# A change to a kernel

A Trainium2 kernel in raw Bass. Each change is traced through the code before it is run; then its result is given, and at the end why.

## The inputs

From the reference program:

~~~python
kernel_name = 'mk_lm_tower_d1_tok_ids512_r4_62af30'
~~~

The reference program's inputs, by name, type and shape:

~~~text
x: int32 [8, 512]
L0_tok_W: float32 [128, 50257]
L0_attn_P: float32 [8, 128, 128]
L0_attn_Q: float32 [8, 128, 128]
L0_attn_gamma: float32 [128]
L0_attn_beta: float32 [128]
L0_attn_W1: float32 [256, 128]
L0_attn_b1: float32 [256]
L0_attn_W2: float32 [128, 256]
L0_attn_b2: float32 [128]
L0_attn_Wp: float32 [128, 128]
L0_attn_bp: float32 [128]
L0_ffn_gate_w: float32 [64, 128]
L0_ffn_w1: float32 [64, 128, 64]
L0_ffn_w3: float32 [64, 128, 64]
L0_ffn_w2: float32 [64, 64, 128]
L0_ffn_sw1: float32 [128, 128]
L0_ffn_sw3: float32 [128, 128]
L0_ffn_sw2: float32 [128, 128]
~~~

## The kernel

This version passes the check below. Parts that the changes do not touch are left out, as marked.

~~~python
from contextlib import ExitStack
import concourse.bass as bass
from concourse import mybir
from concourse.alu_op_type import AluOpType as ALU
ACT = mybir.ActivationFunctionType
AXES = mybir.AxisListType
F32 = mybir.dt.float32
F32R = mybir.dt.float32r
BF16 = mybir.dt.bfloat16
I32 = mybir.dt.int32
U32 = mybir.dt.uint32
P = 128
TOP_K = 2
CAP = 256
# ... lines 15 to 17 left out
DROPPED = 1 << 20
HEADS = 8
GROUPS = 8
FRONT = [f"Q{_h}" for _h in range(HEADS)] + ["SC0", "X", "SC1", "SC2"]
# ... lines 22 to 33 left out
def front_before(i, name):
    if name == "T1":
        i = i - 1
    at = FRONT.index(name)
    if at >= FRONT_BANKS:
        return i * NF + (at - FRONT_BANKS + 2)
    last = max(k for k in range(NF) if k % FRONT_BANKS == at)
    return i * NF + (last + 2 - NF)
LAST_BATCH = 7
BACK = {
    "Y": (0, "W1b", -1), "T4": (0, "Y", 1), "W1b": (0, "T4", -1),
    "T2": (1, "WP", -1), "T3": (1, "T2", 0), "C": (1, "T3", 1), "WP": (1, "C", -1),
    "G": (2, "W2", 0), "W1a": (2, "G", -1), "W2": (2, "W1a", 0),
}
LAST_BEFORE = {"T4": ("W1b", 0), "C": ("WP", 0)}
def back_bank(name):
    return FRONT_BANKS + BACK[name][0]
def tower(nc, ids, embed, pT, qT, gamma, beta, w1T, b1, w2T, b2, wpT, bp, gateT, ew13, ew2, sw1, sw3, sw2, out):
    NB, S, D = out.shape
    C = S // P
    TILES = NB * C
    H = qT.shape[1]
    E = gateT.shape[1]
    EH = ew2.shape[1]
    PAIRS = E // 2
    SLOTS = E * CAP
    HG = H // 2
    SCORE_SCALE = 1.0 / (H * float(D) ** 0.5)
    assert NB == LAST_BATCH + 1 and D == P and C == 4 and H == HEADS and H * C // HG == GROUPS and CAP == 2 * P and EH == P // 2
# ... lines 63 to 72 left out
    with ctx:
        def sb(name, shape, dt=F32):
            return ctx.enter_context(nc.sbuf_tensor(name, shape, dt))
        def sem(name):
            return ctx.enter_context(nc.semaphore(name))
        identity = sb("identity", [P, P])
        upper = sb("upper", [P, P], BF16)
        ones = sb("ones", [P, P], BF16)
        expert_iota = sb("expert_iota", [P, E])
# ... lines 82 to 92 left out
        gate_sb = sb("gate_sb", [P, E])
        sw1_sb, sw3_sb, sw2_sb = sb("sw1_sb", [P, D]), sb("sw3_sb", [P, D]), sb("sw2_sb", [P, D])
        stream = sb("stream", [P, TILES, D])
        pair_slot = sb("pair_slot", [P, NB, TOP_K * C], I32)
        pair_weight = sb("pair_weight", [P, NB, TOP_K * C])
# ... lines 98 to 117 left out
        xf, xf_send = sb("xf", [P, C, D]), sb("xf_send", [P, C, D])
        xft, xft_all = sb("xft", [P, S]), sb("xft_all", [P, NB, S])
        scores = sb("scores", [P, C, E])
        top8, index8 = sb("top8", [P, C, 8]), sb("index8", [P, C, 8], U32)
        index2 = sb("index2", [P, TOP_K, C])
        chosen = sb("chosen", [P, TOP_K, C, E])
        chosen_pos = sb("chosen_pos", [P, TOP_K, C, E])
        either = sb("either", [P, C, E], BF16)
        seen, seen_new = sb("seen", [P, E], BF16), sb("seen_new", [P, E])
        pos = sb("pos", [P, TOP_K, C])
        kept = sb("kept", [P, TOP_K, C])
        pos_in = sb("pos_in", [P, TOP_K, C])
        slot_f = sb("slot_f", [P, TOP_K, C])
        slot_drop = sb("slot_drop", [P, TOP_K, C])
        slot_out = sb("slot_out", [P, TOP_K * C], I32)
        top_sum, top_inv = sb("top_sum", [P, C]), sb("top_inv", [P, C])
        weight = sb("weight", [P, TOP_K, C])
# ... lines 135 to 137 left out
        slot_now = [sb(f"slot_now{k}", [P, TOP_K * C], I32) for k in range(2)]
        y_got = [raw_q, raw_p]
        with ExitStack() as attention:
            def shared_sb(name, shape):
                return attention.enter_context(nc.sbuf_tensor(name, shape, F32R))
# ... lines 143 to 152 left out
        banks = [ctx.enter_context(nc.psum_tensor(f"bank{k}", [P, S], F32)) for k in range(8)]
# ... lines 154 to 177 left out
        full = {n: sem(f"{n}_full") for n in BACK}
        free = {n: sem(f"{n}_free") for n in BACK}
# ... lines 180 to 182 left out
        ln3_rstd, ln3_shift, xf_ready = sem("ln3_rstd"), sem("ln3_shift"), sem("xf_ready")
        top_found, index_found, index_float = sem("top_found"), sem("index_found"), sem("index_float")
        chosen_made, either_made = sem("chosen_made"), sem("either_made")
        seen_sum, seen_made = sem("seen_sum"), sem("seen_made")
        pos_made, kept_made, slot_made = sem("pos_made"), sem("kept_made"), sem("slot_made")
        slots_kept = sem("slots_kept")
        slots_ready, send_ready, rows_sent = sem("slots_ready"), sem("send_ready"), sem("rows_sent")
        weight_step, weight_ready = sem("weight_step"), sem("weight_ready")
        xft_ready = sem("xft_ready")
# ... lines 192 to 197 left out
        y_stored = [sem(f"y_stored{k}") for k in range(PLACES)]
        s1_full, s3_full, s2_full = sem("shared1_full"), sem("shared3_full"), sem("shared2_full")
        shared_silu_ready, shared_hidden_ready, shared_added = sem("shared_silu_ready"), sem("shared_hidden_ready"), sem("shared_added")
        slot_copied = sem("slot_copied")
        y_landed = [[sem(f"y_landed{k}_{c}") for c in range(TOP_K * C)] for k in range(2)]
        pair_added, tiles_done = sem("pair_added"), sem("tiles_done")
        out_stored = sem("out_stored")
        SMALL = 11
        block = ctx.enter_context(nc.Block())
        def wait(eng, s, value):
            if not (isinstance(value, int) and value <= 0):
# ... lines 209 to 214 stand in the diff
        def _(sp):
            sp.dma_start(ids_sb[:], ids).then_inc(w_ids, 16)
            sp.dma_start(raw_q[:], qT).then_inc(w_q, 16)
            sp.dma_start(bp_sb[:], bp.broadcast_to([P, D])).then_inc(w_bp, 16)
            sp.dma_start(raw_p[:], pT).then_inc(w_p, 16)
            for dst, src in ((gamma_sb[:], gamma), (beta_sb[:], beta), (b1_sb[:], b1), (b2_sb[:], b2),
                             (w1_sb[:], w1T), (w2_sb[:], w2T), (wp_sb[:], wpT), (gate_sb[:], gateT),
                             (sw1_sb[:], sw1), (sw3_sb[:], sw3), (sw2_sb[:], sw2)):
                sp.dma_start(dst, src).then_inc(w_small, 16)
            sp.wait_ge(zero_made, 1)
            sp.wait_ge(emb_landed, 16 * C * 3)
            with sp.Fori(0, NZ) as z:
                sp.dma_start(xbuf_z[bass.ds(z, 1)].rearrange("z p n -> p (z n)"), zeros[:].rearrange("p h d -> p (h d)")).then_inc(zero_filled, 16)
            sp.wait_ge(full["Y"], NB)
            sp.wait_ge(rows_sent, 16 * TOP_K * C * (NB - 2))
            sp.dma_start(w13_all[:], ew13.rearrange("q p e f -> p q e f")).then_inc(expert_weights, 16)
            sp.dma_start(w2_all[0:EH], ew2.rearrange("q f e d -> f q e d")).then_inc(expert_weights, 16)
            def load_rows(q, k):
                wait(sp, rows_t_full, q - (PLACES - 1))
                sp.dma_start(rows[k][:], xbuf_v[bass.ds(q, 1)].rearrange("q p e n -> p (q e) n")).then_inc(rows_landed[k], 16)
            sp.wait_ge(rows_sent, 16 * TILES * TOP_K)
# ... lines 236 to 240 left out
            with sp.Fori(0, NB) as i:
                sp.wait_ge(tiles_done, i + 1)
                sp.dma_start(out_v[bass.ds(i, 1)].rearrange("b p c d -> p (b c) d"), stream[:, tile_slice(i), :]).then_inc(out_stored, 16)
            sp.wait_ge(out_stored, 16 * NB)
        @block.gpsimd
        def _(pool):
            pool.memset(identity[:], 0.0).then_inc(const_step, 1)
            pool.memset(upper[:], 1.0).then_inc(const_step, 1)
            pool.memset(ones[:], 1.0).then_inc(const_made, 1)
            pool.memset(minus_half[:], -0.5).then_inc(const_made, 1)
            pool.memset(seen[:], 0.0).then_inc(const_made, 1)
            pool.iota(expert_iota[:], pattern=[[1, E]], base=0, channel_multiplier=0,
# ... lines 253 to 256 left out
            pool.affine_select(out=upper[:], in_=upper[:], compare_op=ALU.is_gt, fill=0.0,
                               base=0, pattern=[[1, P]], channel_multiplier=-1).then_inc(const_made, 1)
            def gather(i, c):
# ... lines 260 to 265 left out
                pool.indirect_dma_start(
                    out=gathered[:, c, :], out_offset=None, in_=embed,
                    in_offset=bass.IndirectOffsetOnAxis(ap=ids_now[:, c:c + 1], axis=0)).then_inc(emb_landed, 16)
# ... lines 269 to 271 left out
            def begin_stream(i):
                pool.wait_ge(emb_masked, i * C + C)
                pool.tensor_tensor(stream[:, tile_slice(i), :], emb[:],
                                   bp_sb[:].unsqueeze(1).broadcast_to([P, C, D]), ALU.add).then_inc(stream_begun, 1)
            def x_low(i):
                pool.wait_ge(x_hi_ready, i + 1)
                pool.tensor_tensor(x_lo[:], xn[:], x_hi[:].bitcast(F32), ALU.subtract).then_inc(x_split, 1)
            def state_low(i):
                pool.wait_ge(state_hi, i + 1)
                pool.tensor_tensor(st_lo[:], state[:], st_hi[:].bitcast(F32), ALU.subtract).then_inc(state_split, 1)
            def mask(i, k):
                pool.wait_ge(front_free, front_count(i, f"SC{k}"))
                carried(pool)
                pool.affine_select(out=sc_hi[:, k % 4], in_=sc_hi[:, k % 4].bitcast(F32), compare_op=ALU.is_ge,
# ... lines 286 to 295 stand in the diff
                    in_=xf_send[:, m % C, :], in_offset=None,
                    bounds_check=SLOTS - 1, oob_is_err=False).then_inc(rows_sent, 16)
            def batch(i, more, behind, routed):
                for c in range(C):
                    if c == 2 and behind:
                        inverse_deviation(rstd2, var2, ln2_var, ln2_rstd, i)
                    if more:
                        gather(i + 1, c)
                for k in range(GROUPS):
                    mask(i, k)
# ... lines 306 to 311 left out
                if routed:
                    for m in range(4):
                        dispatch(i - 1, m)
# ... lines 315 to 318 left out
                if routed:
                    for m in range(4, TOP_K * C):
                        dispatch(i - 1, m)
# ... lines 322 to 329 left out
            pool.wait_ge(q_lo_made, 1)
            pool.memset(zeros[:], 0.0).then_inc(zero_made, 1)
            batch(1, True, True, False)
            pool.wait_ge(zero_filled, 16 * NZ)
            batch(2, True, True, True)
            with pool.Fori(3, NB - 1) as i:
                batch(i, True, True, True)
            batch(NB - 1, False, True, True)
            inverse_deviation(rstd2, var2, ln2_var, ln2_rstd, NB)
            for m in range(TOP_K * C):
# ... lines 340 to 347 stand in the diff
                                   w13_hi[k][:].bitcast(F32), ALU.subtract).then_inc(w13_split, 1)
            for k in range(PLACES):
                w13_low(k, k)
            with pool.Fori(1, PAIRS // PLACES) as g:
                for k in range(PLACES):
                    w13_low(g * PLACES + k, k)
            def copy_slots(i, k):
                wait(pool, tiles_done, i - 1)
                pool.tensor_copy(slot_now[k][:], pair_slot[:, bass.ds(i, 1), :].rearrange("p b m -> p (b m)")).then_inc(slot_copied, 1)
            def fetch(i, k, more=True):
                pool.wait_ge(slot_copied, i + 1)
                carried(pool)
                for m in range(TOP_K * C):
                    if m == 6 and more:
                        copy_slots(i + 1, 1 - k)
                    pool.indirect_dma_start(
                        out=y_got[k][:, m, :], out_offset=None, in_=ybuf,
                        in_offset=bass.IndirectOffsetOnAxis(ap=slot_now[k][:, m:m + 1], axis=0)).then_inc(y_landed[k][m], 16)
            pool.wait_ge(slots_kept, NB)
# ... lines 367 to 377 left out
        def _(act):
            act.preload_act_table(ACT.Sigmoid)
            def embed_in(i):
# ... lines 381 to 383 left out
                for c in range(C):
                    act.activation(emb[:, c, :], gathered[:, c, :], ACT.Copy,
                                   scale=not_pad[:, bass.ds(i * C + c, 1)]).then_inc(emb_masked, 1)
# ... lines 387 to 392 left out
            def x_high(i):
# ... lines 394 to 396 left out
                act.copy(x_hi[:], xn[:]).then_inc(x_hi_ready, 1)
            def leading(i, name, dst, scale=1.0):
                b = banks[front_bank(name)]
                act.wait_ge(front_full, front_count(i, name))
                src = b[:] if len(dst.shape) == 2 else b[:].rearrange("p (a b) -> p a b", b=P)
                act.activation(dst, src, ACT.Copy, scale=scale).then_inc(front_hi, 1)
            def keep_xt(i):
                wait(act, free["Y"], i)
                act.copy(xt[:], banks[front_bank("T1")][:]).then_inc(xt_ready, 1)
            def ln_mid_apply(n):
                act.wait_ge(ln2_shift, n)
                for c in range(C):
                    op = act.activation(z0[:, c, :], banks[back_bank("T2")][:, c * D:(c + 1) * D], ACT.Identity,
                                        scale=rstd2[:, c:c + 1], bias=shift2[:, c:c + 1])
                op.then_inc(free["T2"], 1)
            def gamma_beta(n):
                act.wait_ge(full["T3"], n)
                act.activation(zt[:], banks[back_bank("T3")][:], ACT.Identity, bias=beta_sb[:], scale=gamma_sb[:]).then_inc(free["T3"], 1)
            def relu(n, j):
# ... lines 416 to 440 stand in the diff
                    k = int(name[-1]) if name != "X" else 0
                    if name == "T1":
                        if more:
                            leading(i + 1, "T1", xt_hi[:])
                    elif name.startswith("Q"):
                        leading(i, name, qz_hi[:, k, :], SCORE_SCALE)
# ... lines 447 to 453 stand in the diff
                        leading(i, name, sc_hi[:, k % 4])
                        if name == "SC0" and behind:
                            ln_mid_apply(i)
                        if name == "SC2":
                            act.wait_ge(state_step, i * 3 + 3)
                            act.copy(st_hi[:], state[:]).then_inc(state_hi, 1)
                            if behind:
                                gamma_beta(i)
                        if name == "SC3" and not behind:
                            act.wait_ge(w_p, 16)
                            act.copy(p_hi[:], raw_p[:]).then_inc(p_hi_made, 1)
# ... lines 465 to 468 left out
                        if name == "SC6" and routed:
                            send_copy(i - 1)
# ... lines 471 to 479 left out
                if behind:
                    ln_last_apply(i, i - 1)
            act.wait_ge(w_q, 16)
            act.copy(q_hi[:], raw_q[:]).then_inc(q_hi_made, 1)
            act.wait_ge(pad_made, 1)
            embed_in(0)
            normalise(0)
            leading(0, "T1", xt_hi[:])
            x_high(0)
            batch(0, True, False, False)
            act.wait_ge(w_small, 16 * SMALL)
            batch(1, True, True, False)
            batch(2, True, True, True)
# ... lines 493 to 509 stand in the diff
                act.copy(rows_t_hi[k], banks[k % 2][:]).then_inc(rows_t_hi_ready, 1)
            def silu_of(q, k):
                act.wait_ge(gu_full, q + 1)
                wait(act, hidden_ready, q - 1)
                act.activation(silu[k % 2][EH:P, :], banks[2 + k][0:EH, :], ACT.Silu).then_inc(silu_ready, 1)
            def y_out(q, k):
                act.wait_ge(y_full, q + 1)
                wait(act, y_stored[k], q * (16 // PLACES) - k * (16 // PLACES))
                act.activation(y_sb[k][:].rearrange("p e n -> p (e n)"), banks[6 + k % 2][:], ACT.Copy).then_inc(y_ready, 1)
            def y_store(q, k):
                act.wait_ge(y_ready, q + 1)
                act.dma_start(ybuf_v[bass.ds(q, 1)].rearrange("q p e n -> p (q e) n"), y_sb[k][:]).then_inc(y_stored[k], 16)
# ... lines 522 to 541 left out
            def shared_gate(i):
                act.wait_ge(s1_full, i + 1)
                wait(act, shared_hidden_ready, i)
                act.activation(shared_silu[:].rearrange("p c d -> p (c d)"), banks[0][:], ACT.Silu).then_inc(shared_silu_ready, 1)
# ... lines 546 to 549 left out
        def _(dve):
            dve.wait_ge(w_ids, 16)
            dve.tensor_scalar(not_pad[:], ids_sb[:], float(PADDING_IDX), None, ALU.not_equal).then_inc(pad_made, 1)
            dve.sem_inc(seen_made, 1)
            def mean_var(stats, mv, var, source, s_stats, s_mean, s_var, n):
# ... lines 555 to 562 left out
                dve.tensor_scalar(var[:], mv[:, :, 1], LN_EPS, None, ALU.add).then_inc(s_var, 1)
            def shift(out_ap, mv, rstd, rstd_ready, ready, n):
                dve.wait_ge(rstd_ready, n)
                dve.scalar_tensor_tensor(out_ap[:], mv[:, :, 0], -1.0, rstd[:], ALU.mult, ALU.mult).then_inc(ready, 1)
# ... lines 567 to 569 left out
            def rest(i, name, hi, lo, scale=1.0):
                b = banks[front_bank(name)]
                count = front_count(i, name)
                after_x = FRONT.index(name) > FRONT.index("X")
# ... lines 574 to 578 left out
                src = b[:] if len(hi.shape) == 2 else b[:].rearrange("p (a b) -> p a b", b=P)
                dve.scalar_tensor_tensor(lo, src, scale, hi.bitcast(F32), ALU.mult, ALU.subtract).then_inc(front_free, 1)
            def states(i):
                b = banks[front_bank("X")]
                dve.wait_ge(front_full, front_count(i, "X"))
# ... lines 584 to 586 left out
                dve.tensor_tensor(state[:, 1, :], state[:, 0, :], b[:, D:2 * D], ALU.add).then_inc(state_step, 1)
                dve.wait_ge(state_step, i * 3 + 2)
                dve.tensor_tensor(state[:, 2, :], state[:, 1, :], b[:, 2 * D:3 * D], ALU.add).then_inc(state_step, 1)
                dve.wait_ge(state_step, i * 3 + 3)
                dve.sem_inc(front_free, 1)
            def residual(n):
                dve.wait_ge(full["Y"], n)
                dve.wait_ge(xt_ready, n)
                dve.tensor_tensor(vt[:], banks[back_bank("Y")][:], xt[:], ALU.add).then_inc(free["Y"], 1)
            def ln_mid(n):
                dve.wait_ge(full["T2"], n)
                v = banks[back_bank("T2")][:].rearrange("p (c d) -> p c d", d=D)
                mean_var(stats2, mv2, var2, v, ln2_stats, ln2_mean, ln2_var, n)
            def mlp_out(n):
                dve.wait_ge(full["W2"], n)
                dve.scalar_tensor_tensor(z2t[:], banks[back_bank("W2")][:], b2_sb[:], zt[:], ALU.add, ALU.add).then_inc(free["W2"], 1)
            def attn_out(n, i):
                dve.wait_ge(full["WP"], n)
                dve.wait_ge(stream_begun, n)
                h = stream[:, tile_slice(i), :]
                dve.tensor_tensor(h, banks[back_bank("WP")][:].rearrange("p (c d) -> p c d", d=D), h, ALU.add).then_inc(free["WP"], 1)
            def ln_last(n, i):
                dve.wait_ge(free["WP"], n)
                carried(dve)
                for c in range(C):
                    dve.bn_stats(stats3[:, c, :], stream[:, bass.ds(i * C + c, 1), :].rearrange("p a d -> p (a d)")).then_inc(ln3_stats, 1)
                dve.wait_ge(ln3_stats, n * C)
                carried(dve)
                for c in range(C):
# ... lines 616 to 663 stand in the diff
                dve.wait_ge(weight_step, n * 4 - 3)
                dve.tensor_scalar(top_sum[:], top_sum[:], 1e-20, None, ALU.add).then_inc(weight_step, 1)
                dve.wait_ge(weight_step, n * 4 - 2)
                dve.reciprocal(top_inv[:], top_sum[:]).then_inc(weight_step, 1)
                dve.wait_ge(weight_step, n * 4 - 1)
                dve.tensor_tensor(weight[:], tops, top_inv[:].unsqueeze(1).broadcast_to([P, TOP_K, C]), ALU.mult).then_inc(weight_step, 1)
                dve.wait_ge(weight_step, n * 4)
                dve.scalar_tensor_tensor(pair_weight[:, bass.ds(i, 1), :].rearrange("p b (k c) -> p (b k) c", c=C),
                                         weight[:], ROUTE_SCALE, kept[:], ALU.mult, ALU.mult).then_inc(weight_ready, 1)
            def batch(i, more, behind, routed):
                for name in FRONT:
                    k = int(name[-1]) if name != "X" else 0
# ... lines 676 to 684 left out
                    elif name == "X":
                        states(i)
                    elif name.startswith("SC"):
# ... lines 688 to 691 left out
                        if name == "SC2" and routed:
                            choose(i - 1)
                        if name == "SC3" and routed:
                            choose_either(i - 1)
                        if name == "SC6":
                            if more:
                                shift(shift1, mv1, rstd1, ln1_rstd, ln1_shift, i + 2)
                            if routed:
                                route(i - 1)
                    else:
                        c, g = k // 2, k % 2
                        at = (slice(None), slice(HG * g, HG * g + HG), slice(c * P, (c + 1) * P))
                        rest(i, name, ut_hi[at], ut_lo[at])
# ... lines 705 to 708 left out
                        if name == "U4" and routed:
                            slots(i - 1, i - 2)
# ... lines 711 to 729 left out
            with dve.Fori(3, NB - 1) as i:
                batch(i, True, True, True)
            batch(NB - 1, False, True, True)
            ln_mid(NB)
            choose(NB - 1)
            shift(shift2, mv2, rstd2, ln2_rstd, ln2_shift, NB)
            choose_either(NB - 1)
            route(NB - 1)
            slots(NB - 1, NB - 2)
            mlp_out(NB)
            attn_out(NB, NB - 1)
# ... lines 741 to 750 stand in the diff
                dve.tensor_copy(w13_hi[k][:], w13_all[:, bass.ds(q, 1)].rearrange("p q e f -> p (q e) f")).then_inc(w13_hi_ready, 1)
            def rows_out(q, k):
                dve.wait_ge(rows_t_hi_ready, q + 1)
                dve.tensor_tensor(rows_t_lo[k], banks[k % 2][:], rows_t_hi[k].bitcast(F32), ALU.subtract).then_inc(rows_t_ready, 1)
            def hidden_of(q, k):
                dve.wait_ge(silu_ready, q + 1)
                wait(dve, y_full, q - 1)
                dve.tensor_tensor(hidden[k % 2][0:EH, :], banks[2 + k][EH:P, :], silu[k % 2][EH:P, :], ALU.mult).then_inc(hidden_ready, 1)
            def expert_step(p, k):
                if not (isinstance(p, int) and p + 4 >= PAIRS):
                    rows_out(p + 4, k)
# ... lines 762 to 779 left out
            def shared(i):
                dve.wait_ge(shared_silu_ready, i + 1)
                dve.wait_ge(s3_full, i + 1)
                dve.tensor_tensor(shared_hidden[:].rearrange("p c d -> p (c d)"), banks[1][:],
                                  shared_silu[:].rearrange("p c d -> p (c d)"), ALU.mult).then_inc(shared_hidden_ready, 1)
                dve.wait_ge(s2_full, i + 1)
                h = stream[:, tile_slice(i), :]
                dve.tensor_tensor(h, banks[2][:].rearrange("p (c d) -> p c d", d=D), h, ALU.add).then_inc(shared_added, 1)
            def add_pairs(i, k, landed):
                dve.wait_ge(shared_added, i + 1)
                for m in range(TOP_K * C):
# ... lines 791 to 793 left out
                    h = stream[:, bass.ds(i * C + m % C, 1), :].rearrange("p a d -> p (a d)")
                    w = pair_weight[:, bass.ds(i, 1), m:m + 1].rearrange("p a m -> p (a m)")
                    op = dve.scalar_tensor_tensor(h, y_got[k][:, m, :], w, h, ALU.mult, ALU.add)
# ... lines 797 to 805 left out
        def _(pe):
# ... lines 807 to 809 left out
                    pe.matmul(out_ap, ah, bh, start=start and n == 0, stop=False)
                    pe.matmul(out_ap, ah, bl, start=False, stop=False)
                    last = pe.matmul(out_ap, al, bh, start=False, stop=stop and n == len(pairs) - 1)
                return last
            def front_slot(i, name):
                wait(pe, front_free, front_before(i, name))
                return banks[front_bank(name)]
            def back_slot(n, name):
                _, before, further = BACK[name]
                if n is NB and name in LAST_BEFORE:
# ... lines 820 to 827 stand in the diff
                b = front_slot(i, "T1")
                pe.wait_ge(xn_ready, i * C + C)
                transposes(b, lambda c: xn[:, c, :]).then_inc(front_full, 1)
            def qz(i, h):
                b = front_slot(i, f"Q{h}")
                product(b[:], [(q_hi[:, h, :], q_lo[:, h, :], xt_hi[:], xt_lo[:])]).then_inc(front_full, 1)
            def outer(i):
                b = front_slot(i, "X")
                pe.wait_ge(x_split, i + 1)
                for c in range(C - 1):
                    op = product(b[:, c * D:(c + 1) * D], [(x_hi[:, c, :], x_lo[:, c, :], x_hi[:, c, :], x_lo[:, c, :])])
                op.then_inc(front_full, 1)
            def score(i, k):
                c, g = k // 2, k % 2
                b = front_slot(i, f"SC{k}")
                at = (slice(None), slice(HG * g, HG * g + HG), slice(c * P, (c + 1) * P))
                xs = slice(c * P, (c + 1) * P)
                product(b[:].rearrange("p (a b) -> p a b", b=P),
                        [(xt_hi[:, xs], xt_lo[:, xs], qz_hi[at], qz_lo[at])]).then_inc(front_full, 1)
            def weighted(i, k):
                c, g = k // 2, k % 2
                b = front_slot(i, f"U{k}")
                at = (slice(None), slice(HG * g, HG * g + HG), slice(c * P, (c + 1) * P))
                pe.wait_ge(masked, i * GROUPS + k + 1)
                pairs = [(x_hi[:, c, :], x_lo[:, c, :], sc_hi[:, k % 4], sc_lo[:, k % 4])]
                if c:
                    if k == 2:
                        pe.wait_ge(state_split, i + 1)
                    pairs.append((st_hi[:, c - 1, :], st_lo[:, c - 1, :], qz_hi[at], qz_lo[at]))
                product(b[:].rearrange("p (a b) -> p a b", b=P), pairs).then_inc(front_full, 1)
            def y_product(n):
                b = back_slot(n, "Y")
# ... lines 860 to 864 left out
                op.then_inc(full["Y"], 1)
            def t2(n):
                b = back_slot(n, "T2")
                pe.wait_ge(free["Y"], n)
                transposes(b, lambda c: vt[:, c * P:(c + 1) * P]).then_inc(full["T2"], 1)
            def t3(n):
                b = back_slot(n, "T3")
                pe.wait_ge(free["T2"], n)
                transposes(b, lambda c: z0[:, c, :]).then_inc(full["T3"], 1)
            def mlp_in(n):
                pe.wait_ge(free["T3"], n)
                for j, name in enumerate(("W1a", "W1b")):
                    b = back_slot(n, name)
                    pe.matmul(b[:], w1_sb[:, j * P:(j + 1) * P], zt[:], start=True, stop=True).then_inc(full[name], 1)
            def mlp_down(n):
                b = back_slot(n, "W2")
                pe.wait_ge(free["W1b"], n)
                pe.matmul(b[:], w2_sb[:, 0, :], m1[:, 0, :], start=True, stop=False)
                pe.matmul(b[:], w2_sb[:, 1, :], m1[:, 1, :], start=False, stop=True).then_inc(full["W2"], 1)
            def project(n):
                b = back_slot(n, "WP")
                pe.wait_ge(free["W2"], n)
# ... lines 887 to 911 stand in the diff
                for h in range(H):
                    if h == 3 and routed:
                        t4(i - 1)
                    if h == 4 and behind:
                        t2(i)
                    if h == 6 and routed:
                        gate(i - 1)
                    if front_bank(f"Q{h}") == front_bank("T1"):
                        pe.wait_ge(xt_ready, i + 1)
                    qz(i, h)
# ... lines 922 to 929 left out
                for k in range(3, GROUPS):
# ... lines 931 to 934 left out
                    if k == 5 and routed:
                        counts(i - 1)
# ... lines 937 to 951 left out
            batch(1, True, True, False)
            batch(2, True, True, True)
            with pe.Fori(3, NB - 1) as i:
                batch(i, True, True, True)
            batch(NB - 1, False, True, True)
            t4(NB - 1)
            t2(NB)
            gate(NB - 1)
            t3(NB)
            counts(NB - 1)
# ... lines 962 to 970 stand in the diff
                for m in range(4):
                    op = pe.transpose(banks[k % 2][:, m * P:(m + 1) * P],
                                      rows[k][:, m // 2, (m % 2) * D:(m % 2 + 1) * D], identity[:])
                op.then_inc(rows_t_full, 1)
            def gate_up(q, k):
                pe.wait_ge(rows_t_ready, q + 1)
                pe.wait_ge(w13_split, q + 1)
                wait(pe, hidden_ready, q - (PLACES - 1))
                for e in range(2):
                    at = slice(e * 2 * P, (e + 1) * 2 * P)
                    op = product(banks[2 + k][:, at], [(w13_hi[k][:, e, :], w13_lo[k][:, e, :], rows_t_hi[k][:, at], rows_t_lo[k][:, at])])
                op.then_inc(gu_full, 1)
            def down(q, k):
                pe.wait_ge(hidden_ready, q + 1)
                wait(pe, y_ready, q - 1)
                for m in range(4):
                    op = pe.matmul(banks[6 + k % 2][:, m * D:(m + 1) * D], hidden[k % 2][0:EH, m * P:(m + 1) * P],
                                   w2_all[0:EH, bass.ds(q, 1), m // 2, :].rearrange("p q d -> p (q d)"),
                                   start=True, stop=True)
                op.then_inc(y_full, 1)
            def expert_step(p, k):
                if not (isinstance(p, int) and p + 4 >= PAIRS):
                    rows_in(p + 4, k)
                if not (isinstance(p, int) and p + 2 >= PAIRS):
# ... lines 995 to 1001 stand in the diff
            gate_up(1, 1)
            for p in range(PLACES):
                expert_step(p, p)
            with pe.Fori(1, PAIRS // PLACES - 1) as g:
                for k in range(PLACES):
                    expert_step(g * PLACES + k, k)
            for k in range(PLACES):
                expert_step(PAIRS - PLACES + k, k)
            pe.wait_ge(hidden_ready, PAIRS)
            def shared(i):
                x = xft_all[:, bass.ds(i, 1), :].rearrange("p b s -> p (b s)")
                wait(pe, shared_silu_ready, i)
                pe.matmul(banks[0][:], sw1_sb[:], x, start=True, stop=True).then_inc(s1_full, 1)
                wait(pe, shared_hidden_ready, i)
                pe.matmul(banks[1][:], sw3_sb[:], x, start=True, stop=True).then_inc(s3_full, 1)
                pe.wait_ge(shared_hidden_ready, i + 1)
                wait(pe, shared_added, i)
                for c in range(C):
                    op = pe.matmul(banks[2][:, c * D:(c + 1) * D], shared_hidden[:, c, :], sw2_sb[:], start=True, stop=True)
# ... lines 1021 to 1024 left out
def kernel(**inputs):
# ... lines 1026 to 1029 left out
    nb, s = a["x"].shape
    d = a["L0_tok_W"].shape[0]
    e, _, eh = a["L0_ffn_w1"].shape
    tiles = nb * s // P
    w13 = np.concatenate([a["L0_ffn_w1"], a["L0_ffn_w3"]], axis=2)
    laid = {
        "ids": a["x"].reshape(tiles, P).T,
# ... lines 1037 to 1056 left out
    for name, v in laid.items():
        v = np.ascontiguousarray(v)
        arrays[f"in_{name}"] = v
        args.append(nc.dram_tensor(f"in_{name}", v.shape, mybir.dt.from_np(v.dtype), kind="ExternalInput").ap())
# ... lines 1061 to 1064 left out
~~~

## The check

Each version is built for the chip and then run in the instruction-level simulator with its race detector on. The run must end, and the outputs must be finite and agree with the reference within bounds. A version can fail by a data race, a semaphore race, a deadlock, NaN or inf, wrong values, a read of memory that it has not written, or a refusal by the build. The simulator fills memory that was never written with NaN and refuses most reads of bytes that still belong to an earlier tile.

## Change 1, to the kernel above

~~~diff
--- before.py
+++ after.py
@@ -209,6 +209,12 @@
                 eng.wait_ge(s, value)
         def carried(eng):
             eng.sem_inc(wait_carried, 1)
+        def tiles_of(half):
+            return range(C) if half is None else range(half * C // 2, (half + 1) * C // 2)
+        def upto(n, half):
+            return n if half is None else n + half
+        def tiles_upto(n, half):
+            return n * C if half is None else (n - 1) * C + (half + 1) * C // 2
         def tile_slice(i):
             return bass.ds(i * C, C)
         @block.sync
@@ -286,10 +292,10 @@
                                    fill=0.0, base=0, pattern=[[0, HG], [1, P]], channel_multiplier=-1)
                 pool.affine_select(out=sc_lo[:, k % 4], in_=sc_lo[:, k % 4].bitcast(F32), compare_op=ALU.is_ge,
                                    fill=0.0, base=0, pattern=[[0, HG], [1, P]], channel_multiplier=-1).then_inc(masked, 1)
-            def dispatch(n, m):
-                if m == 0:
-                    pool.wait_ge(send_ready, n)
-                    pool.wait_ge(slots_ready, n)
+            def dispatch(n, m, half=None):
+                if m == 0 or half is not None:
+                    pool.wait_ge(send_ready, upto(n, half))
+                    pool.wait_ge(slots_ready, upto(n, half))
                     carried(pool)
                 pool.indirect_dma_start(
                     out=xbuf, out_offset=bass.IndirectOffsetOnAxis(ap=slot_out[:, m:m + 1], axis=0),
@@ -340,8 +346,10 @@
                 if m == 4:
                     inverse_deviation(rstd3, var3, ln3_var, ln3_rstd, NB)
                 dispatch(NB - 1, m)
-            for m in range(TOP_K * C):
-                dispatch(NB, m)
+            for half in range(2):
+                for k in range(TOP_K):
+                    for c in tiles_of(half):
+                        dispatch(NB, k * C + c, half)
             def w13_low(q, k):
                 pool.wait_ge(w13_hi_ready, q + 1)
                 pool.tensor_tensor(w13_lo[k][:], w13_all[:, bass.ds(q, 1)].rearrange("p q e f -> p (q e) f"),
@@ -416,25 +424,31 @@
                 name = "W1a" if j == 0 else "W1b"
                 act.wait_ge(full[name], n)
                 act.activation(m1[:, j, :], banks[back_bank(name)][:], ACT.Relu, bias=b1_sb[:, j:j + 1]).then_inc(free[name], 1)
-            def ln_last_apply(n, i):
+            def ln_last_apply(n, i, half=None):
                 act.wait_ge(ln3_shift, n)
                 wait(act, send_ready, n - 1)
-                for c in range(C):
+                for c in tiles_of(half):
                     op = act.activation(xf[:, c, :], stream[:, bass.ds(i * C + c, 1), :].rearrange("p a d -> p (a d)"),
                                         ACT.Identity, scale=rstd3[:, c:c + 1], bias=shift3[:, c:c + 1])
                 op.then_inc(xf_ready, 1)
-            def send_copy(n):
-                act.wait_ge(xf_ready, n)
+            def send_copy(n, half=None):
+                act.wait_ge(xf_ready, upto(n, half))
                 wait(act, rows_sent, (n - 1) * (16 * TOP_K * C))
-                act.copy(xf_send[:], xf[:]).then_inc(send_ready, 1)
-            def copy_xft(n, i):
-                act.wait_ge(full["T4"], n)
-                act.activation(xft[:], banks[back_bank("T4")][:], ACT.Copy).then_inc(xft_ready, 1)
+                t = tiles_of(half)
+                act.copy(xf_send[:, t[0]:t[-1] + 1], xf[:, t[0]:t[-1] + 1]).then_inc(send_ready, 1)
+            def copy_xft(n, half=None):
+                act.wait_ge(full["T4"], upto(n, half))
+                t = tiles_of(half)
+                at = slice(t[0] * P, (t[-1] + 1) * P)
+                act.activation(xft[:, at], banks[back_bank("T4")][:, at], ACT.Copy).then_inc(xft_ready, 1)
+            def keep_xft(i):
                 act.activation(xft_all[:, bass.ds(i, 1), :].rearrange("p b s -> p (b s)"), banks[back_bank("T4")][:],
                                ACT.Copy).then_inc(free["T4"], 1)
-            def gate_sigmoid(n):
-                act.wait_ge(full["G"], n)
-                act.activation(scores[:], banks[back_bank("G")][:, 0:C * E].rearrange("p (c e) -> p c e", e=E),
+            def gate_sigmoid(n, half=None):
+                act.wait_ge(full["G"], upto(n, half))
+                t = tiles_of(half)
+                act.activation(scores[:, t[0]:t[-1] + 1],
+                               banks[back_bank("G")][:, t[0] * E:(t[-1] + 1) * E].rearrange("p (c e) -> p c e", e=E),
                                ACT.Sigmoid).then_inc(free["G"], 1)
             def batch(i, more, behind, routed):
                 for name in FRONT:
@@ -447,7 +461,8 @@
                         if name == "Q0":
                             keep_xt(i)
                         if name == "Q3" and routed:
-                            copy_xft(i - 1, i - 2)
+                            copy_xft(i - 1)
+                            keep_xft(i - 2)
                         if name == "Q6" and routed:
                             gate_sigmoid(i - 1)
                     elif name.startswith("SC"):
@@ -493,17 +508,19 @@
             with act.Fori(3, NB - 1) as i:
                 batch(i, True, True, True)
             batch(NB - 1, False, True, True)
-            copy_xft(NB - 1, NB - 2)
+            copy_xft(NB - 1)
+            keep_xft(NB - 2)
             gate_sigmoid(NB - 1)
             ln_mid_apply(NB)
             send_copy(NB - 1)
             gamma_beta(NB)
             relu(NB, 0)
             relu(NB, 1)
-            ln_last_apply(NB, NB - 1)
-            copy_xft(NB, NB - 1)
-            gate_sigmoid(NB)
-            send_copy(NB)
+            for step in (lambda half: ln_last_apply(NB, NB - 1, half), lambda half: copy_xft(NB, half),
+                         lambda half: gate_sigmoid(NB, half), lambda half: send_copy(NB, half)):
+                step(0)
+                step(1)
+            keep_xft(NB - 1)
             def rows_high(q, k):
                 act.wait_ge(rows_t_full, q + 1)
                 wait(act, gu_full, q - (PLACES - 1))
@@ -616,48 +633,64 @@
                     dve.bn_aggr(mv3[:, c, :], stats3[:, c, :]).then_inc(ln3_mean, 1)
                 dve.wait_ge(ln3_mean, n * C)
                 dve.tensor_scalar(var3[:], mv3[:, :, 1], LN_EPS, None, ALU.add).then_inc(ln3_var, 1)
-            def choose(n):
-                dve.wait_ge(free["G"], n)
+            def choose(n, half=None):
+                t = tiles_of(half)
+                at = slice(t[0], t[-1] + 1)
+                dve.wait_ge(free["G"], upto(n, half))
                 carried(dve)
-                for c in range(C):
+                for c in t:
                     dve.max(top8[:, c, :], scores[:, c, :]).then_inc(top_found, 1)
-                dve.wait_ge(top_found, n * C)
+                dve.wait_ge(top_found, tiles_upto(n, half))
                 carried(dve)
-                for c in range(C):
+                for c in t:
                     dve.max_index(index8[:, c, :], top8[:, c, :], scores[:, c, :]).then_inc(index_found, 1)
-                dve.wait_ge(index_found, n * C)
-                dve.tensor_copy(index2[:], index8[:, :, 0:TOP_K].rearrange("p c k -> p k c")).then_inc(index_float, 1)
-            def choose_either(n):
-                dve.wait_ge(index_float, n)
-                dve.tensor_tensor(chosen[:], index2[:].unsqueeze(3).broadcast_to([P, TOP_K, C, E]),
-                                  expert_iota[:].unsqueeze(1).unsqueeze(1).broadcast_to([P, TOP_K, C, E]),
+                dve.wait_ge(index_found, tiles_upto(n, half))
+                dve.tensor_copy(index2[:, :, at], index8[:, at, 0:TOP_K].rearrange("p c k -> p k c")).then_inc(index_float, 1)
+            def choose_either(n, half=None):
+                t = tiles_of(half)
+                at, shape = slice(t[0], t[-1] + 1), [P, TOP_K, len(t), E]
+                dve.wait_ge(index_float, upto(n, half))
+                dve.tensor_tensor(chosen[:, :, at], index2[:, :, at].unsqueeze(3).broadcast_to(shape),
+                                  expert_iota[:].unsqueeze(1).unsqueeze(1).broadcast_to(shape),
                                   ALU.is_equal).then_inc(chosen_made, 1)
-                dve.wait_ge(chosen_made, n)
-                dve.tensor_tensor(either[:], chosen[:, 0], chosen[:, 1], ALU.add).then_inc(either_made, 1)
-                dve.wait_ge(either_made, n)
-            def route(n):
-                dve.wait_ge(full["C"], n)
-                before = banks[back_bank("C")][:, 0:C * E].rearrange("p (c e) -> p c e", e=E)
+                dve.wait_ge(chosen_made, upto(n, half))
+                dve.tensor_tensor(either[:, at], chosen[:, 0, at], chosen[:, 1, at], ALU.add).then_inc(either_made, 1)
+                dve.wait_ge(either_made, upto(n, half))
+            def route(n, half=None):
+                t = tiles_of(half)
+                at = slice(t[0], t[-1] + 1)
+                dve.wait_ge(full["C"], upto(n, half))
+                before = banks[back_bank("C")][:, t[0] * E:(t[-1] + 1) * E].rearrange("p (c e) -> p c e", e=E)
                 for k in range(TOP_K):
-                    op = dve.tensor_tensor(chosen_pos[:, k], before, chosen[:, k], ALU.mult)
+                    op = dve.tensor_tensor(chosen_pos[:, k, at], before, chosen[:, k, at], ALU.mult)
                     op.then_inc(pos_made, 1)
                 dve.sem_inc(free["C"], 1)
-                dve.tensor_reduce(seen_new[:], either[:].rearrange("p c e -> p e c"), AXES.X, ALU.add).then_inc(seen_sum, 1)
-                dve.wait_ge(pos_made, n * 3 - 1)
-                dve.tensor_reduce(pos[:], chosen_pos[:], AXES.X, ALU.add).then_inc(pos_made, 1)
-                dve.wait_ge(seen_sum, n)
-                dve.tensor_tensor(seen[:], seen[:], seen_new[:], ALU.add).then_inc(seen_made, 1)
-            def slots(n, i):
-                dve.wait_ge(pos_made, n * 3)
-                dve.tensor_scalar(kept[:], pos[:], float(CAP), None, ALU.is_lt).then_inc(kept_made, 1)
-                dve.tensor_scalar(pos_in[:], pos[:], float(CAP - 1), None, ALU.min).then_inc(kept_made, 1)
-                dve.wait_ge(kept_made, n * 2)
-                dve.scalar_tensor_tensor(slot_f[:], index2[:], float(CAP), pos_in[:], ALU.mult, ALU.add).then_inc(slot_made, 1)
-                dve.tensor_scalar(slot_drop[:], kept[:], -float(DROPPED), float(DROPPED), ALU.mult, ALU.add).then_inc(slot_made, 1)
+                if half is None:
+                    dve.tensor_reduce(seen_new[:], either[:].rearrange("p c e -> p e c"), AXES.X, ALU.add).then_inc(seen_sum, 1)
+                dve.wait_ge(pos_made, upto(n, half) * 3 - 1)
+                dve.tensor_reduce(pos[:, :, at], chosen_pos[:, :, at], AXES.X, ALU.add).then_inc(pos_made, 1)
+                if half is None:
+                    dve.wait_ge(seen_sum, n)
+                    dve.tensor_tensor(seen[:], seen[:], seen_new[:], ALU.add).then_inc(seen_made, 1)
+            def slots(n, i, half=None):
+                t = tiles_of(half)
+                at = slice(t[0], t[-1] + 1)
+                m = upto(n, half)
+                dve.wait_ge(pos_made, m * 3)
+                dve.tensor_scalar(kept[:, :, at], pos[:, :, at], float(CAP), None, ALU.is_lt).then_inc(kept_made, 1)
+                dve.tensor_scalar(pos_in[:, :, at], pos[:, :, at], float(CAP - 1), None, ALU.min).then_inc(kept_made, 1)
+                dve.wait_ge(kept_made, m * 2)
+                dve.scalar_tensor_tensor(slot_f[:, :, at], index2[:, :, at], float(CAP), pos_in[:, :, at],
+                                         ALU.mult, ALU.add).then_inc(slot_made, 1)
+                dve.tensor_scalar(slot_drop[:, :, at], kept[:, :, at], -float(DROPPED), float(DROPPED),
+                                  ALU.mult, ALU.add).then_inc(slot_made, 1)
                 wait(dve, rows_sent, (n - 1) * (16 * TOP_K * C))
-                dve.wait_ge(slot_made, n * 2)
-                dve.tensor_tensor(slot_out[:].rearrange("p (k c) -> p k c", c=C), slot_f[:], slot_drop[:], ALU.add).then_inc(slots_ready, 1)
-                dve.tensor_copy(pair_slot[:, bass.ds(i, 1), :].rearrange("p b (k c) -> p (b k) c", c=C), slot_f[:]).then_inc(slots_kept, 1)
+                dve.wait_ge(slot_made, m * 2)
+                dve.tensor_tensor(slot_out[:].rearrange("p (k c) -> p k c", c=C)[:, :, at], slot_f[:, :, at],
+                                  slot_drop[:, :, at], ALU.add).then_inc(slots_ready, 1)
+                if half != 0:
+                    dve.tensor_copy(pair_slot[:, bass.ds(i, 1), :].rearrange("p b (k c) -> p (b k) c", c=C),
+                                    slot_f[:]).then_inc(slots_kept, 1)
             def weights(n, i):
                 tops = top8[:, :, 0:TOP_K].rearrange("p c k -> p k c")
                 dve.tensor_tensor(top_sum[:], tops[:, 0], tops[:, 1], ALU.add).then_inc(weight_step, 1)
@@ -741,10 +774,14 @@
             ln_last(NB, NB - 1)
             weights(NB - 1, NB - 2)
             shift(shift3, mv3, rstd3, ln3_rstd, ln3_shift, NB)
-            choose(NB)
-            choose_either(NB)
-            route(NB)
-            slots(NB, NB - 1)
+            choose(NB, 0)
+            choose_either(NB, 0)
+            choose(NB, 1)
+            route(NB, 0)
+            slots(NB, NB - 1, 0)
+            choose_either(NB, 1)
+            route(NB, 1)
+            slots(NB, NB - 1, 1)
             weights(NB, NB - 1)
             def w13_high(q, k):
                 wait(dve, gu_full, q - (PLACES - 1))
@@ -820,8 +857,8 @@
                     before, further = LAST_BEFORE[name]
                 wait(pe, free[before], n + further)
                 return banks[back_bank(name)]
-            def transposes(dst, src):
-                for c in range(C):
+            def transposes(dst, src, tiles=range(C)):
+                for c in tiles:
                     op = pe.transpose(dst[:, c * P:(c + 1) * P], src(c), identity[:])
                 return op
             def t1(i):
@@ -887,25 +924,27 @@
                 for c in range(C):
                     op = pe.matmul(b[:, c * D:(c + 1) * D], z2t[:, c * P:(c + 1) * P], wp_sb[:], start=True, stop=True)
                 op.then_inc(full["WP"], 1)
-            def t4(n):
+            def t4(n, half=None):
                 b = back_slot(n, "T4")
-                pe.wait_ge(xf_ready, n)
-                transposes(b, lambda c: xf[:, c, :]).then_inc(full["T4"], 1)
-            def gate(n):
+                pe.wait_ge(xf_ready, upto(n, half))
+                transposes(b, lambda c: xf[:, c, :], tiles_of(half)).then_inc(full["T4"], 1)
+            def gate(n, half=None):
                 b = back_slot(n, "G")
-                pe.wait_ge(xft_ready, n)
-                for c in range(C):
+                pe.wait_ge(xft_ready, upto(n, half))
+                for c in tiles_of(half):
                     op = pe.matmul(b[:, c * E:(c + 1) * E], xft[:, c * P:(c + 1) * P], gate_sb[:], start=True, stop=True)
                 op.then_inc(full["G"], 1)
-            def counts(n):
+            def counts(n, half=None):
+                t = tiles_of(half)
+                at = slice(t[0] * E, (t[-1] + 1) * E)
                 b = back_slot(n, "C")
-                pe.wait_ge(either_made, n)
+                pe.wait_ge(either_made, upto(n, half))
                 pe.wait_ge(seen_made, n)
-                pe.matmul(b[:, 0:C * E], upper[:], either[:], start=True, stop=False)
-                for c in range(C):
+                pe.matmul(b[:, at], upper[:], either[:, t[0]:t[-1] + 1], start=True, stop=False)
+                for c in t:
                     for before in range(c):
                         pe.matmul(b[:, c * E:(c + 1) * E], ones[:], either[:, before, :], start=False, stop=False)
-                op = pe.matmul(b[:, 0:C * E], ones[:], seen[:].unsqueeze(1).broadcast_to([P, C, E]), start=False, stop=True)
+                op = pe.matmul(b[:, at], ones[:], seen[:].unsqueeze(1).broadcast_to([P, len(t), E]), start=False, stop=True)
                 op.then_inc(full["C"], 1)
             def batch(i, more, behind, routed):
                 pe.wait_ge(front_free, front_count(i, "T1"))
@@ -962,9 +1001,11 @@
             mlp_in(NB)
             mlp_down(NB)
             project(NB)
-            t4(NB)
-            gate(NB)
-            counts(NB)
+            for half in range(2):
+                t4(NB, half)
+                gate(NB, half)
+            for half in range(2):
+                counts(NB, half)
             def rows_in(q, k):
                 pe.wait_ge(rows_landed[k], q * (16 // PLACES) - k * (16 // PLACES) + 16)
                 wait(pe, rows_t_ready, q - 1)
@@ -995,7 +1036,7 @@
                     gate_up(p + 2, (k + 2) % PLACES)
                 down(p, k)
             pe.wait_ge(expert_weights, 16 * 2)
-            pe.wait_ge(free["C"], NB)
+            pe.wait_ge(free["C"], NB + 1)
             for q in range(PLACES):
                 rows_in(q, q)
             gate_up(0, 0)
~~~

### Trace

1. Hunks in order.
- Helpers: `tiles_of` (half 0 gives tiles 0,1; half 1 gives 2,3), `upto` (n+half), `tiles_upto`.
- Pool `dispatch`: waits on `send_ready` and `slots_ready` per half; the tail dispatches batch NB by halves.
- ACT: `ln_last_apply`, `send_copy`, `copy_xft`, `gate_sigmoid` take a half; `keep_xft` is split off. Touched: xf, xf_send, xft, xft_all, scores, banks T4 and G.
- ACT batch call and tail: each step runs for half 0 then half 1; `keep_xft(NB - 1)` comes last.
- DVE: `choose`, `choose_either`, `route`, `slots` by halves; the `seen` update is skipped for halves; `pair_slot` is copied only when `half != 0`. Bank C, `pos_made`, `free["C"]`.
- DVE tail: new interleaved order.
- PE: `transposes`, `t4`, `gate`, `counts` by halves; tail order t4(0), gate(0), t4(1), gate(1), counts(0), counts(1).
- PE: `free["C"]` final wait becomes NB+1.

2. Counts, with NB=8, C=4. Batches 1..7 with `half=None` leave `xf_ready`, `full["T4"]`, `xft_ready`, `full["G"]`, `free["G"]`, `full["C"]`, `send_ready`, `slots_ready` at 7. Half 0 raises each to 8 = `upto(8,0)`, half 1 to 9 = `upto(8,1)`. `tiles_upto(8,0)` = 28+2 = 30 and `tiles_upto(8,1)` = 32, matching two `top_found` increments per half. `pos_made` is 21 after batch 7; half 0 waits 23 then 24, half 1 waits 26 then 27, three increments per half. `kept_made` and `slot_made` wait 16 then 18. `free["C"]` ends at 9, the new wait. `slots_kept` gains one increment in half 1 and ends at 8 = NB. The thresholds all agree.

3. Do the tail queues form a cycle? ACT order: `ln_last_apply` 0, 1; `copy_xft` 0, 1; `gate_sigmoid` 0, 1; `send_copy` 0, 1; `keep_xft`. PE order: t4(0), gate(0), t4(1), gate(1).
- ACT half 0 of `ln_last_apply` gives `xf_ready`=8; half 1 waits `ln3_shift`>=8 and `send_ready`>=7, both already met, and gives 9.
- PE t4(0) waits `xf_ready`>=8 and gives `full["T4"]`=8.
- ACT `copy_xft(8,0)` gives `xft_ready`=8.
- PE gate(0): `back_slot` waits `free["W2"]`>=8, from DVE `mlp_out(NB)`, earlier; `xft_ready`>=8 is met; `full["G"]`=8.
- PE t4(1): `n is NB` selects `LAST_BEFORE["T4"]`, so `free["W1b"]`>=8, met by `relu(NB, 1)`; `xf_ready`>=9 is met; `full["T4"]`=9.
- ACT `copy_xft(8,1)` gives `xft_ready`=9, PE gate(1) gives `full["G"]`=9, and both sigmoids run.
- DVE: choose(0), choose_either(0) gives `either_made`=8, choose(1) needs `free["G"]`=9, route(0) needs `full["C"]`=8 from counts(0), which needs `either_made`>=8 and `seen_made`>=8 (one initial increment plus seven). choose_either(1) releases counts(1), which releases route(1).
Every wait is satisfiable, so the queues drain.

4. Bank T4. Does PE's write of half 1 overlap ACT's read of half 0? `copy_xft(8,0)` reads columns 0:256 and increments `xft_ready` to 8 on completion. PE waits `pe.wait_ge(xft_ready, upto(n, half))` in gate(0), which precedes t4(1) in its stream, so the transposes into columns 256:512 are issued after that read has finished. ACT's `copy_xft(8,1)` waits `full["T4"]`>=9. That wait in gate(0) closes it.

5. `keep_xft(7)` has no wait of its own. It follows `copy_xft(8,1)`, whose wait on `full["T4"]`>=9 covers all four transposes. Does anything overwrite the bank before it finishes, now that it runs last? After counts(1) PE waits only `expert_weights` and `free["C"]`>=9, then `rows_in` writes `banks[k % 2]` and `gate_up` writes `banks[2 + k]`. The T4 bank is `FRONT_BANKS + 0`. `FRONT_BANKS` and `PLACES` are in lines left out, as are ACT's lines 522 to 541. `gate_up` waits `rows_t_ready`, which follows `rows_t_hi_ready` from ACT's `rows_high`, later in ACT's stream than `keep_xft`. `rows_in` waits `rows_landed`, behind `rows_sent` for all tiles. This place yields no finding from the printed lines.

6. Bank G, `FRONT_BANKS + 2`. gate(0) writes columns 0:2E and raises `full["G"]` to 8. gate(1) writes columns 2E:4E of the same 2 KiB bank (`[P, S]` fp32, S=512), all 128 partitions. Its waits are `free["W2"]`>=8 and `xft_ready`>=9. ACT runs `copy_xft(8,1)`, which raises `xft_ready` to 9, and its next instruction is `gate_sigmoid(8,0)`, waiting `full["G"]`>=8, already met, since t4(1) came after gate(0). So the completion of `copy_xft(8,1)` releases PE's matmuls into bank G at the moment ACT starts reading `banks[back_bank("G")][:, 0:2E]`. Is there a wait by gate(1) on `free["G"]`>=8? `BACK["G"]` is `(2, "W2", 0)`, and `LAST_BEFORE` has no "G" entry, so there is none. The Trainium skill, "PSUM — Partial Sum Buffer", states that a TensorE write and a ScalarE read on one bank and quadrant collide even on disjoint columns, and that guarding must be by bank and quadrant, not by address. PE's write of half 1 and ACT's read of half 0 are ordered by nothing: a PSUM bank conflict, present on every schedule as a missing edge.

7. Bank C, `FRONT_BANKS + 1`. counts(1) waits `free["WP"]`>=8 and `either_made`>=9. DVE issues route(0), then `slots(NB, NB - 1, 0)` with `dve.wait_ge(pos_made, m * 3)` = 24, which includes both increments on the multiplies that read the bank; only later does choose_either(1) raise `either_made` to 9. The reads of half 0 therefore finish before counts(1) writes. Values: the `start=True` matmul of counts(1) clears the bank's written-bits, but half 0's group is complete and already read; columns 2E:4E are overwritten and then accumulated with `either[:, before]` for before < c, tiles 0 and 1 included, written before `either_made` reached 8. The running count is the same as before.

8. SBUF halves. `xf`, `xft`, `scores`, `top8`, `index8`, `index2`, `chosen`, `either`, `pos`, `kept`, `slot_f` are written in disjoint tile slices. `send_copy(8,1)` writes `xf_send[:, 2:4]` while half 0 DMAs read tiles `m % C` = 0,1 (m = 0,1,4,5). `slot_out` half 1 writes columns 2,3,6,7 while those DMAs read columns 0,1,4,5; the elements are disjoint. Both halves wait `rows_sent`>=7·128=896 against batch 7's sends. The `pair_slot` copy reads all of `slot_f` after `slot_made`>=18. `weights(NB, NB - 1)` reads whole `top8` and `kept`, behind waits on `top_found`=32 and `kept_made`=18. Skipping `seen` for the last batch is harmless, as no later `counts` exists.

9. Multi-increment waits. `dispatch` half 0 waits `send_ready`>=8 and `slots_ready`>=8; each has a single in-order producer whose increments sit on engine instructions, so 8 can only mean half 0. No new buffer is allocated, and operands keep their engines and memories.

10. Weighing. Counts close, no cycle exists, values match the unsplit form, and banks T4 and C are guarded. Bank G is not: gate(1)'s matmuls and `gate_sigmoid(8,0)` share a bank with no semaphore between them and are released together. The remaining doubt is whether the race detector tracks PSUM by bank or by bytes, since the columns are disjoint; the Trainium skill does not say, though the check counts bank conflicts as races. The forecast is a data race, a PSUM bank conflict on bank G in the last batch.

Verdict before the run: it fails with a data race (chance of passing: 14 in 100).

### Result

The version failed with a data race.

~~~text
PsumBankConflict: PSUM bank conflict (core 0): PE WRITE(bank7) and the earlier Activation READ(bank7) both use PSUM bank 7, partitions 0-31, and nothing orders them: the earlier instruction is Activation instruction #409 and engine PE is only synchronized with Activation instructions through #408.
Prior Instruction I-1553 : ACT Activation wait:S[G_full]>=8 out=[dt.float32@scores_set:[[256, 128], [1, 128]]] in=[dt.float32@bank7_set:[[512, 128], [1, 128]], 0, 1, 0] func=ActivationFunctionType.Sigmoid  update:S[G_free]++1
Current Instruction I-4284 :  PE Matmult wait:S[xft_ready]>=9 out=[dt.float32@bank7_set+128:[[512, 128], [1, 64]]] in=[dt.float32@gate_sb_set:[[64, 128], [1, 64]], dt.float32@xft_set+256:[[512, 128], [1, 128]]] start_tensor_calc=True stop_tensor_calc=True tile_size=(128, 128) tile_position=(0, 0) 
~~~

## Trying a fix

Step 6 found this fault: PE I-4284, released by `xft_ready`>=9, writes bank7 columns from 128, and nothing orders it after Activation #409 (I-1553), which is reading that bank. The second-half `gate` must wait for `free["G"]`>=8, which I-1553 itself raises.

~~~diff
--- before.py
+++ after.py
@@ -932,4 +932,6 @@
                 b = back_slot(n, "G")
                 pe.wait_ge(xft_ready, upto(n, half))
+                if half:
+                    pe.wait_ge(free["G"], n + half - 1)
                 for c in tiles_of(half):
                     op = pe.matmul(b[:, c * E:(c + 1) * E], xft[:, c * P:(c + 1) * P], gate_sb[:], start=True, stop=True)
~~~

`free["G"]` is 7 after batch 7, so 8 means the half 0 sigmoid has finished reading bank7. That sigmoid needs only `full["G"]`>=8 from `gate(NB, 0)`, already issued, so no cycle arises. The halves stay split, and banks T4 and C already have their orders. What remains is a hidden second conflict, for instance the strided halves of `slot_out` beside the scatters, or left-out code; both seem less likely than a pass. Chance of passing: 88 in 100.

The patched version passed the check.

The run reported no conflict on bank7 and none that the first report could have hidden; the patched version was not run on a chip. The note before the run says that the sigmoid needs only `full["G"]`>=8, which is incomplete: in ACT's queue it also stands behind `copy_xft(NB, 1)`, which needs `full["T4"]`>=9 from `t4(NB, 1)`. PE issues that before `gate(NB, 1)`, so there is still no cycle. The patch cures the fault: `free["G"]`>=8 means that the half 0 sigmoid has finished its read. It gives up only the overlap of that read with `gate(NB, 1)`. Running `gate_sigmoid(NB, 0)` before `copy_xft(NB, 1)` in the ACT tail would give the same order, untested.

## Why change 1 failed

The rule comes from the Trainium skill, "PSUM — Partial Sum Buffer": two engines on one bank and quadrant must be ordered, even on disjoint columns.

In the passing kernel all four matmuls came before the single `full["G"]` increment, and, in every batch but the last, the bank's next writer, "W1a", waited on `free["G"]`.

A chip would likely be harmed too (not run): one completion releases both accesses, and that skill page reports a `PSUM_COLLISION` error and wrong read data when they overlap.

The trace in hindsight. Step 6 decided it, and it holds.

The result settles the doubt of step 10: for two engines in PSUM the detector does not go by bytes, since columns 0:128 and 128:192 are disjoint and it still reported the pair. It also gives E = 64 and `FRONT_BANKS` = 5 (bank7 = `FRONT_BANKS` + 2).

Step 5 rested on left-out lines (`FRONT_BANKS`, `PLACES`, part of ACT's expert loop). Steps 4 and 7 closed banks T4 and C from printed waits. The first run stopped at bank7 and could not confirm bank C or the late `keep_xft`; the patched version keeps both banks and the late `keep_xft` as change 1 left them, and it passed. The trace named no second fault, and the run of the patched version showed none.

To carry over. When a stage that fills a PSUM bank is split into halves, check for each bank that the PE write of the second half and the first half's reader are ordered, by a direct wait or through a chain of waits, or that they use different banks or quadrants; disjoint columns in one bank and quadrant do not separate them.
